# A change to a kernel

A Trainium2 kernel in raw Bass. Each change is traced through the code before it is run; then its result is given, and at the end why.

## The inputs

From the reference program:

~~~python
kernel_name = 'mk_decoder_postln_d1_seqx_r8_f940e2'
~~~

The reference program's inputs, by name, type and shape:

~~~text
x: float32 [16, 128, 256]
fside_S2_0: float32 [128]
ctx_2048: float32 [16, 128, 256]
L0_attn_wq: float32 [256, 256]
L0_attn_wk: float32 [256, 256]
L0_attn_wv: float32 [256, 256]
L0_attn_wo: float32 [256, 256]
L0_attn_fq1_w: float32 [16, 16]
L0_attn_fq1_b: float32 [16]
L0_attn_fq2_w: float32 [16, 16]
L0_attn_fq2_b: float32 [16]
L0_attn_fk1_w: float32 [16, 16]
L0_attn_fk1_b: float32 [16]
L0_attn_fk2_w: float32 [16, 16]
L0_attn_fk2_b: float32 [16]
L0_attn_norm_w: float32 [16]
L0_xattn_k: float32 [16, 256]
L0_ffn_gate_W_packed: int32 [2048, 128]
L0_ffn_gate_scales: float32 [2048, 8]
L0_ffn_up_W_packed: int32 [2048, 128]
L0_ffn_up_scales: float32 [2048, 8]
L0_ffn_down_W_packed: int32 [256, 1024]
L0_ffn_down_scales: float32 [256, 64]
~~~

## The kernel

This version passes the check below. Parts that the changes do not touch are left out, as marked.

~~~python
import concourse.bass as bass
from concourse import mybir
from contextlib import ExitStack
F32 = mybir.dt.float32
F32R = mybir.dt.float32r
I32 = mybir.dt.int32
ALU = mybir.AluOpType
ACT = mybir.ActivationFunctionType
AX = mybir.AxisListType
P = 128
B, S, D = 16, 128, 256
H, DK = 16, 16
NB = 4
G = B // NB
T = NB * S
KT = D // P
HT = 8
CH, CI = 16, 8
F = 2048
NT = F // P
QC = 256
NQ = F // QC
LN_EPS = 1e-5
RMS_EPS = 1e-5
def count(eng, sem, per_group, g, k):
    value = per_group * g + k
    if isinstance(value, int) and value <= 0:
        return
    eng.wait_ge(sem, value)
def decoder_layer(nc, x, xT, ctx, ctxT, wq, wk, wvT, woT, fT, bias, skip, toep,
# ... lines 31 to 36 left out
    with ExitStack() as stack:
        def sb(name, shape, dt=F32):
            return stack.enter_context(nc.sbuf_tensor(name, shape, dt))
        def sem(name):
            return stack.enter_context(nc.semaphore(name))
# ... lines 42 to 44 left out
        ffn_hi = sb("ffn_hi", [P, 3, 2, F], F32R)
        ffn_lo = sb("ffn_lo", [P, 3, 2, F], F32R)
        toep_sb = sb("toep_sb", [P, CH, 2 * P])
        ident = sb("ident", [P, P])
        causal = sb("causal", [P, P])
        head_one = sb("head_one", [P, HT, DK])
        head_mean = sb("head_mean", [P, P])
        skip_mat = sb("skip_mat", [P, CH, CI])
        head_sel = sb("head_sel", [P, HT])
        f_small = sb("f_small", [P, 4, DK])
        b_small = sb("b_small", [P, 6])
        skip_sb = sb("skip_sb", [P, 1])
        minus_half = sb("minus_half", [P, 1])
        act_bias = sb("act_bias", [P, 3])
        xT_sb = sb("xT_sb", [P, KT, T])
        x1T_sb = sb("x1T_sb", [P, KT, T])
        conv_sb = sb("conv_sb", [P, KT, NB, S])
        x_sb = sb("x_sb", [P, NB, D])
        ctxT_sb = sb("ctxT_sb", [P, KT, T])
        gate_q = sb("gate_q", [P, 2, T])
        o_sb = gate_q
        qT_sb = sb("qT_sb", [P, KT, T])
        ms_sb = qT_sb
        kT_sb = sb("kT_sb", [P, KT, T])
        prod_sb = kT_sb
        sc_sb = sb("sc_sb", [P, 2, 4, P])
        v_sb = sb("v_sb", [P, NB, HT, 3 * DK])
        ctx_sb = sb("ctx_sb", [P, NB, D])
        ve = sb("ve", [P, 3, NB])
        st = sb("st", [P, 3, NB, 6])
        mv = sb("mv", [P, 3, NB, 2])
        x2_sb = sb("x2_sb", [P, NB, D])
        qbd = sb("qbd", [P, 4, T])
        kv_sb = qbd[:, 0:2, :]
        z_sb = qbd[:, 2:4, :]
        psum = [stack.enter_context(nc.psum_tensor(f"bank{i}", [P, T], F32)) for i in range(8)]
        fb = psum[0:4]
        gate_ps, up_ps = psum[4], psum[5]
        down_ps = psum[6:8]
        def sems(*names):
            return [sem(n) for n in names]
        ld_fold, ld_wo, ld_toep, ld_small, ld_xT, ld_x, ld_ctxT, ld_ctx, stored = sems(
            "ld_fold", "ld_wo", "ld_toep", "ld_small", "ld_xT", "ld_x", "ld_ctxT", "ld_ctx", "stored")
        ld_w = sems("ld_w_even", "ld_w_odd")
        fold_mm, proj_mm, v_mm, s_mm, o_mm, ms_mm, wo_mm, x1T_mm = sems(
            "fold_mm", "proj_mm", "v_mm", "s_mm", "o_mm", "ms_mm", "wo_mm", "x1T_mm")
        y_mm, cT_mm, skip_mm, x2T_mm, gate_mm, up_mm, down_mm = sems(
            "y_mm", "cT_mm", "skip_mm", "x2T_mm", "gate_mm", "up_mm", "down_mm")
        fold_ready, q2_ready, v_ready, sq_ready, ms_ready, x1T_ready = sems(
            "fold_ready", "q2_ready", "v_ready", "sq_ready", "ms_ready", "x1T_ready")
        x2hi_ready, gelu_ready, ihi_ready, relu_ready, whi_ready = sems(
            "x2hi_ready", "gelu_ready", "ihi_ready", "relu_ready", "whi_ready")
        dve_const, bd_ready, qk_ready, qbd_ready, sm_ready, on_ready, z_ready, conv_ready = sems(
            "dve_const", "bd_ready", "qk_ready", "qbd_ready", "sm_ready", "on_ready", "z_ready", "conv_ready")
        half_ready, sk_ready, x2lo_ready, inter_ready = sems(
            "half_ready", "sk_ready", "x2lo_ready", "inter_ready")
        code_ready, sign_ready, scale_ready, sum4_ready, wlo_ready = sems(
            "code_ready", "sign_ready", "scale_ready", "sum4_ready", "wlo_ready")
        y_ready, st_ready, mv_ready, ve_ready, ln_ready = (
            sems(*[f"{n}{i}" for i in (1, 2, 3)]) for n in ("y_ready", "st_ready", "mv_ready", "ve_ready", "ln_ready"))
        x1_ready, x2_ready, res_ready = ln_ready
        filled, const_ready, pool_mask, rms_ready, kv_ready, prod_ready, ilo_ready, sum6_ready, deq_ready = sems(
# ... lines 107 to 109 left out
        with ExitStack() as early:
            def sbe(name, shape, dt=F32):
                return early.enter_context(nc.sbuf_tensor(name, shape, dt))
# ... lines 113 to 130 left out
        def channels(tile, kt, h):
            return tile[:, kt, :].rearrange("p (b c) -> p b c", c=S)[:, :, h * CI:(h + 1) * CI]
        def pairs(tile, i):
            return tile[:, i, :].rearrange("p (k b j i) -> p k b j i", k=KT, b=NB, i=CI)
        units = [(m, c) for m in range(3) for c in range(NQ)]
        NU = 2 * len(units)
        UPS = -(-NU // NT)
        packed = [(gate_p, gate_s), (up_p, up_s), (down_p, down_s)]
        slots = [[] for _ in range(NT)]
        slots[0] = [("proj", 0), ("proj", 1)]
        slots[1] = [("proj", 2), ("proj", 3), ("qbd", 0)]
        slots[2] = [("vproj", 0), ("proj", 4), ("proj", 5)]
        slots[3] = [("vproj", 1), ("proj", 6), ("proj", 7)]
        scores = [("score", u) for u in range(16)]
        slots[4] = scores[0:4] + [("qbd", 1)]
        slots[5] = scores[4:8] + [("qbd", 2)]
        slots[6] = scores[8:12] + [("qbd", 3)]
        slots[7] = scores[12:16] + [("score", 16), ("rms", 0)]
        slots[8] = [("rms", 1), ("outproj", 0), ("outproj", 1)]
        slots[9] = [("x1T", 0)]
        slots[10] = [("conv", h) for h in range(0, 3)]
        slots[11] = [("conv", h) for h in range(3, 6)]
        slots[12] = [("conv", h) for h in range(6, 9)]
        slots[13] = [("conv", h) for h in range(9, 12)]
        slots[14] = [("conv", h) for h in range(12, 15)]
        slots[15] = [("conv", 15)]
        def run(stages, g, slot):
            for name, k in slots[slot]:
                if name in stages:
                    stages[name](g, k)
        def schedule(eng, front, finish, ffn, tail, unpack):
            for s in range(NT):
                for n in range(UPS * s, UPS * (s + 1)):
                    unpack(n)
                run(front, 0, s)
            for n in range(UPS * NT, NU + 2):
                unpack(n)
            finish(0)
            with eng.Fori(1, G) as g:
                for s in range(NT):
                    ffn(g - 1, s)
                    run(front, g, s)
                tail(g - 1)
                finish(g)
            for s in range(NT):
                ffn(G - 1, s)
            tail(G - 1)
        block = stack.enter_context(nc.Block())
        @block.sync
        def _(sp):
            def load(g):
                tok, seq = (g * T, g * NB) if isinstance(g, int) else (sp.snap(g * T), sp.snap(g * NB))
                count(sp, proj_mm, 8, g, 0)
                sp.dma_start(xT_sb[:], xT_v[:, :, bass.ds(tok, T)]).then_inc(ld_xT, 16)
                if isinstance(g, int):
                    sp.wait_ge(fold_mm, 4)
                count(sp, z_ready, 16, g, 0)
                sp.dma_start(ctxT_sb[:], ctxT_v[:, :, bass.ds(tok, T)]).then_inc(ld_ctxT, 16)
                count(sp, x2_ready, NB, g, 0)
                sp.dma_start(x_sb[:], x_v[:, bass.ds(seq, NB), :]).then_inc(ld_x, 16)
                sp.dma_start(ctx_sb[:], ctx_v[:, bass.ds(seq, NB), :]).then_inc(ld_ctx, 16)
            def store(g):
                at = sp.snap(g * NB) if not isinstance(g, int) else g * NB
                count(sp, res_ready, NB, g, NB)
                sp.dma_start(out_v[:, bass.ds(at, NB), :], x2_sb[:]).then_inc(stored, 16)
            sp.dma_start(f_small[:], fT.rearrange("n p e -> p n e")).then_inc(ld_small, 16)
            sp.dma_start(b_small[:, 0:5], bias).then_inc(ld_small, 16)
            sp.dma_start(skip_sb[:], skip).then_inc(ld_small, 16)
            sp.dma_start(raw_wq, wq.rearrange("(k p) n -> p k n", p=P)).then_inc(ld_fold, 16)
            sp.dma_start(raw_wk, wk.rearrange("(k p) n -> p k n", p=P)).then_inc(ld_fold, 16)
            sp.dma_start(wv_sb[:], wvT.rearrange("(k p) n -> p k n", p=P)).then_inc(ld_wo, 16)
            sp.dma_start(wo_sb[:], woT.rearrange("(k p) n -> p k n", p=P)).then_inc(ld_wo, 16)
            load(0)
            sp.dma_start(toep_sb[:], toep.rearrange("h p n -> p h n")).then_inc(ld_toep, 16)
            with sp.Fori(1, G) as g:
                load(g)
                store(g - 1)
            store(G - 1)
            sp.wait_ge(stored, 16 * G)
        @block.gpsimd
        def _(pool):
            def fetch(u):
                m, c = units[u]
                codes, scales = packed[m]
                pool.dma_start(raw_w[:, u % 2, :], codes[:, c * QC:(c + 1) * QC]).then_inc(ld_w[u % 2], 16)
                src = scales[:, c * QC:(c + 1) * QC].unsqueeze(1).broadcast_to([HT, P // HT, QC])
                pool.dma_start(raw_s[:, u % 2, :], src).then_inc(ld_w[u % 2], 16)
            fetch(0)
            fetch(1)
            nc.gpsimd.memset(ident[:], 0.0).then_inc(filled, 1)
            nc.gpsimd.memset(causal[:], 1.0).then_inc(filled, 1)
            nc.gpsimd.memset(head_one[:], 1.0).then_inc(filled, 1)
            nc.gpsimd.memset(skip_mat[:], 1.0).then_inc(filled, 1)
            nc.gpsimd.memset(minus_half[:], -0.5).then_inc(filled, 1)
            nc.gpsimd.memset(v_sb[:], 0.0).then_inc(filled, 1)
            nc.gpsimd.memset(act_bias[:, 0:1], RMS_EPS).then_inc(filled, 1)
            nc.gpsimd.memset(act_bias[:, 1:2], -0.5).then_inc(filled, 1)
            nc.gpsimd.memset(act_bias[:, 2:3], -1.5).then_inc(filled, 1)
            pool.wait_ge(filled, 9)
            masks = ((head_one, HT, DK), (skip_mat, CH, CI))
            for tile, n, w in masks:
                nc.gpsimd.affine_select(out=tile[:], in_=tile[:], compare_op=ALU.is_ge, fill=0.0, base=0,
                                        pattern=[[-w, n], [0, w]], channel_multiplier=1).then_inc(pool_mask, 1)
            pool.wait_ge(pool_mask, 2)
            for tile, n, w in masks:
                nc.gpsimd.affine_select(out=tile[:], in_=tile[:], compare_op=ALU.is_ge, fill=0.0, base=w - 1,
# ... lines 237 to 239 left out
            nc.gpsimd.affine_select(out=causal[:], in_=causal[:], compare_op=ALU.is_ge, fill=0.0,
                                    base=0, pattern=[[1, P]], channel_multiplier=-1).then_inc(const_ready, 1)
            def unpack(step):
                n = step - 1
                if n < 0 or n >= NU:
                    return
                pool.wait_ge(relu_ready, 2 * n + 2)
                pool.wait_ge(sum4_ready, n + 1)
                nc.gpsimd.tensor_tensor(relu6[:, n % 2], relu4[:, n % 2], relu6[:, n % 2], ALU.subtract)\
                    .then_inc(sum6_ready, 1)
                pool.wait_ge(sum6_ready, n + 1)
                pool.wait_ge(scale_ready, n + 1)
                if n >= 2:
                    pool.wait_ge(whi_ready, n - 1)
                    pool.wait_ge(wlo_ready, n - 1)
                nc.gpsimd.tensor_tensor(weight[:, n % 2], relu6[:, n % 2], sgn_scale[:, n % 2], ALU.mult)\
                    .then_inc(deq_ready, 1)
                if n % 2 and n // 2 + 2 < len(units):
                    fetch(n // 2 + 2)
            def rms(g, mt):
                count(pool, ms_ready, 2, g, mt + 1)
                nc.gpsimd.tensor_tensor(ms_sb[:, mt, :], ms_sb[:, mt, :], minus_half[:].broadcast_to([P, T]),
                                        ALU.pow).then_inc(rms_ready, 1)
            def rstd(g, ln):
                count(pool, ve_ready[ln], 2, g, 2)
                nc.gpsimd.tensor_tensor(ve[:, ln, :], ve[:, ln, :], minus_half[:].broadcast_to([P, NB]),
                                        ALU.pow).then_inc(rstd_ready[ln], 1)
            def outproj(g, j):
                if j == 1:
                    rstd(g, 0)
            def x1T(g, _):
                count(pool, x1_ready, NB, g, NB)
                count(pool, ld_ctx, 16, g, 16)
                count(pool, s_mm, 16, g, 16)
                nc.gpsimd.tensor_tensor(prod_sb[:].rearrange("p k t -> p (k t)"),
                                        x_sb[:].rearrange("p b f -> p (b f)"),
                                        ctx_sb[:].rearrange("p b f -> p (b f)"), ALU.mult).then_inc(prod_ready, 1)
            def conv(g, h):
                if h == 0:
                    count(pool, ld_ctxT, 16, g, 16)
                    count(pool, x1T_ready, 2, g, 2)
                    count(pool, s_mm, 16, g, 16)
                if h >= 2:
                    count(pool, y_mm, 16, g, h - 1)
                for kt in range(KT):
                    v_i = channels(x1T_sb, kt, h).unsqueeze(2).broadcast_to([P, NB, CI, CI])
                    c_j = channels(ctxT_sb, kt, h).unsqueeze(3).broadcast_to([P, NB, CI, CI])
                    nc.gpsimd.tensor_tensor(pairs(kv_sb, h % 2)[:, kt], v_i, c_j, ALU.mult).then_inc(kv_ready, 1)
            def finish(g):
                rstd(g, 1)
            def ffn(g, n):
                count(pool, ihi_ready, NT, g, n + 1)
                if n >= 2:
                    count(pool, down_mm, NT, g, n - 1)
                nc.gpsimd.tensor_tensor(inter_lo[:, n % 2, :], inter[:], inter_hi[:, n % 2, :].bitcast(F32),
                                        ALU.subtract).then_inc(ilo_ready, 1)
            def tail(g):
                rstd(g, 2)
            schedule(pool, {"rms": rms, "outproj": outproj, "x1T": x1T, "conv": conv}, finish, ffn, tail, unpack)
        @block.scalar
        def _(act):
            for i in range(4):
                act.wait_ge(fold_mm, i + 1)
                nc.scalar.activation(fold_w[:, i].rearrange("p k n -> p (k n)"), fb[i][:, :], ACT.Copy)\
                    .then_inc(fold_ready, 1)
            act.wait_ge(filled, 9)
            act.wait_ge(bd_ready, 1)
            def unpack(n):
                if n < NU:
                    act.wait_ge(code_ready, n + 1)
                    if n >= 2:
                        act.wait_ge(sum6_ready, n - 1)
                    nc.scalar.activation(relu4[:, n % 2], code[:, n % 2], ACT.Relu, bias=act_bias[:, 1:2],
                                         scale=0.125)\
                        .then_inc(relu_ready, 1)
                    if n >= 2:
                        act.wait_ge(deq_ready, n - 1)
                    nc.scalar.activation(relu6[:, n % 2], code[:, n % 2], ACT.Relu, bias=act_bias[:, 2:3],
                                         scale=0.25).then_inc(relu_ready, 1)
                if 1 <= n <= NU:
                    act.wait_ge(deq_ready, n)
                    (m, c), w = units[(n - 1) // 2], (n - 1) % 2
                    nc.scalar.activation(ffn_hi[:, m, w, c * QC:(c + 1) * QC], weight[:, (n - 1) % 2], ACT.Copy)\
                        .then_inc(whi_ready, 1)
            def proj(g, p):
                if p % 2:
                    return
                is_q = p % 4 == 0
                count(act, proj_mm, 8, g, p + 1)
                count(act, qk_ready, 4, g, p // 2 - 1)
                if p < 4:
                    count(act, wo_mm, 2, g, 0)
                nc.scalar.activation(gate_q[:, (p // 2) % 2, :], fb[0][:, :], ACT.Identity,
                                     scale=DK ** -0.5 if is_q else 1.0,
                                     bias=b_small[:, 5:6] if is_q else b_small[:, 3:4]).then_inc(q2_ready, 1)
            def vproj(g, j):
                count(act, v_mm, 2, g, j + 1)
                count(act, o_mm, 16, g, 0)
                nc.scalar.activation(
                    v_sb[:, 2 * j:2 * j + 2].rearrange("p b t (w e) -> p (b t) w e", e=DK)[:, :, 0:3:2, :],
                    fb[2 + j][:, :].rearrange("p (n w e) -> p n w e", w=2, e=DK), ACT.Copy).then_inc(v_ready, 1)
            def rms(g, mt):
                count(act, o_mm, 16, g, 8 * mt + 8)
                count(act, qbd_ready, 4, g, 4)
                nc.scalar.activation(ms_sb[:, mt, :], fb[2 + mt][:, :], ACT.Square).then_inc(sq_ready, 1)
                count(act, ms_mm, 2, g, mt + 1)
                nc.scalar.activation(ms_sb[:, mt, :], fb[mt][:, :], ACT.Identity, bias=act_bias[:, 0:1])\
                    .then_inc(ms_ready, 1)
            def x1T(g, _):
                for j in range(KT):
                    count(act, x1T_mm, 2, g, j + 1)
                    nc.scalar.activation(x1T_sb[:, j, :], fb[2 + j][:, :], ACT.Copy).then_inc(x1T_ready, 1)
            def finish(g):
                if isinstance(g, int):
                    act.wait_ge(wlo_ready, NU)
                count(act, up_mm, NT, g, 0)
                for w in range(2):
                    count(act, x2T_mm, 2, g, w + 1)
                    nc.scalar.activation(x2T_hi[:, w, :], fb[w][:, :], ACT.Copy).then_inc(x2hi_ready, 1)
            def ffn(g, n):
                count(act, gate_mm, NT, g, n + 1)
                count(act, ilo_ready, NT, g, n)
                nc.scalar.activation(inter[:], gate_ps[:, :], ACT.Gelu_apprx_tanh).then_inc(gelu_ready, 1)
                count(act, inter_ready, NT, g, n + 1)
                if n >= 2:
                    count(act, down_mm, NT, g, n - 1)
                nc.scalar.activation(inter_hi[:, n % 2, :], inter[:], ACT.Copy).then_inc(ihi_ready, 1)
            schedule(act, {"proj": proj, "vproj": vproj, "rms": rms, "x1T": x1T}, finish, ffn, lambda g: None, unpack)
        @block.vector
        def _(dve):
            dve.wait_ge(ld_small, 48)
            dve.wait_ge(const_ready, 4)
            for i in range(4):
                nc.vector.tensor_tensor(f_bd[:, i, :].rearrange("p (h e) -> p h e", e=DK), head_one[:],
                                        f_small[:, i, :].unsqueeze(1).broadcast_to([P, HT, DK]), ALU.mult)\
                    .then_inc(dve_const, 1)
            nc.vector.tensor_scalar(head_mean[:], head_one[:].rearrange("p h e -> p (h e)"), 1.0 / DK, None,
                                    ALU.mult).then_inc(dve_const, 1)
            nc.vector.tensor_copy(head_sel[:], head_one[:, :, 0]).then_inc(dve_const, 1)
            nc.vector.tensor_scalar(skip_mat[:], skip_mat[:], skip_sb[:, 0:1], None, ALU.mult).then_inc(dve_const, 1)
            nc.vector.tensor_scalar(b_small[:, 5:6], b_small[:, 1:2], DK ** -0.5, None, ALU.mult).then_inc(bd_ready, 1)
            dve.wait_ge(ld_wo, 32)
            nc.vector.tensor_scalar(wo_sb[:], wo_sb[:], b_small[:, 4:5], None, ALU.mult).then_inc(dve_const, 1)
            dve.wait_ge(dve_const, 8)
            def unpack(n):
                if n < NU:
                    u, w = n // 2, n % 2
                    dve.wait_ge(ld_w[u % 2], 32 * (u // 2 + 1))
                    if n >= 2:
                        dve.wait_ge(relu_ready, 2 * n - 2)
                        dve.wait_ge(deq_ready, n - 1)
                    nc.vector.tensor_scalar(code[:, n % 2], raw_w[:, u % 2], 4 * w, 7, ALU.logical_shift_right,
                                            ALU.bitwise_and).then_inc(code_ready, 1)
                    if n:
                        dve.wait_ge(scale_ready, n)
                    nc.vector.tensor_scalar(sign[:], raw_w[:, u % 2], 4 * w, 8, ALU.logical_shift_right,
                                            ALU.bitwise_and).then_inc(sign_ready, 1)
                    dve.wait_ge(sign_ready, n + 1)
                    nc.vector.scalar_tensor_tensor(sgn_scale[:, n % 2], sign[:], 4.0, raw_s[:, u % 2],
                                                   ALU.subtract, ALU.mult).then_inc(scale_ready, 1)
                if 1 <= n <= NU:
                    q = n - 1
                    dve.wait_ge(relu_ready, 2 * q + 1)
                    nc.vector.scalar_tensor_tensor(relu4[:, q % 2], code[:, q % 2], -0.125, relu4[:, q % 2],
                                                   ALU.mult, ALU.subtract).then_inc(sum4_ready, 1)
                if n >= 2:
                    q = n - 2
                    (m, c), w = units[q // 2], q % 2
                    dve.wait_ge(whi_ready, q + 1)
                    nc.vector.tensor_tensor(ffn_lo[:, m, w, c * QC:(c + 1) * QC], weight[:, q % 2],
                                            ffn_hi[:, m, w, c * QC:(c + 1) * QC].bitcast(F32), ALU.subtract)\
                        .then_inc(wlo_ready, 1)
            def proj(g, p):
# ... lines 413 to 421 left out
                nc.vector.scalar_tensor_tensor((qT_sb if is_q else kT_sb)[:, mt, :], fb[1][:, :],
                                               b_small[:, 0:1] if is_q else b_small[:, 2:3],
                                               gate_q[:, (p // 2) % 2, :], ALU.add, ALU.mult).then_inc(qk_ready, 1)
            def spread(g, u):
                mt, hc = u // 2, u % 2
                count(dve, qk_ready, 4, g, 2 * mt + 1)
                count(dve, s_mm, 16, g, 4 * u)
                count(dve, y_mm, 16, g, 0)
                count(dve, conv_ready, 16, g, 0)
                for k in range(4):
                    h = 4 * hc + k
                    last = nc.vector.tensor_scalar(qbd[:, k, :], qT_sb[:, mt, :], head_sel[:, h:h + 1], None, ALU.mult)
                last.then_inc(qbd_ready, 1)
            def score(g, u):
                if u == 16:
                    return
                count(dve, s_mm, 16, g, u + 1)
                count(dve, o_mm, 16, g, u - 1)
                nc.vector.tensor_tensor(sc_sb[:, u % 2], fb[u % 2][:, :].rearrange("p (h c) -> p h c", c=P),
                                        causal[:].unsqueeze(1).broadcast_to([P, 4, P]), ALU.mult).then_inc(sm_ready, 1)
            def rms(g, mt):
                count(dve, rms_ready, 2, g, mt + 1)
                count(dve, qk_ready, 4, g, 4)
                count(dve, ms_mm, 2, g, mt + 1)
                nc.vector.tensor_tensor(o_sb[:, mt, :], fb[2 + mt][:, :], ms_sb[:, mt, :], ALU.mult)\
                    .then_inc(on_ready, 1)
            def stats(g, ln, tile, j):
                for b in (2 * j, 2 * j + 1):
                    if b == 0:
                        count(dve, ln_ready[ln], NB, g, 0)
                    if b == 2:
                        count(dve, st_ready[ln], NB, g, 2)
                    nc.vector.bn_stats(st[:, ln, b, :], tile[:, b, :]).then_inc(st_ready[ln], 1)
                if j == 0:
                    return
                for b in (0, 1):
                    nc.vector.bn_aggr(mv[:, ln, b, :], st[:, ln, b, :]).then_inc(mv_ready[ln], 1)
                count(dve, st_ready[ln], NB, g, 4)
                count(dve, mv_ready[ln], NB, g, 2)
                nc.vector.tensor_scalar(ve[:, ln, 0:2], mv[:, ln, 0:2, 1], LN_EPS, None, ALU.add).then_inc(ve_ready[ln], 1)
                for b in (2, 3):
                    nc.vector.bn_aggr(mv[:, ln, b, :], st[:, ln, b, :]).then_inc(mv_ready[ln], 1)
            def normalise(g, ln, tile, into):
                count(dve, mv_ready[ln], NB, g, NB)
                nc.vector.tensor_scalar(ve[:, ln, 2:4], mv[:, ln, 2:4, 1], LN_EPS, None, ALU.add).then_inc(ve_ready[ln], 1)
                count(dve, rstd_ready[ln], 1, g, 1)
                for b in range(NB):
                    nc.vector.tensor_scalar(into[:, b, :], tile[:, b, :], mv[:, ln, b, 0:1], ve[:, ln, b:b + 1],
                                            ALU.subtract, ALU.mult).then_inc(ln_ready[ln], 1)
            def outproj(g, j):
                count(dve, wo_mm, 2, g, j + 1)
                count(dve, ld_x, 16, g, 16)
                both = x_sb[:, 2 * j:2 * j + 2].rearrange("p b f -> p (b f)")
                nc.vector.tensor_tensor(both, fb[j][:, :], both, ALU.add).then_inc(y_ready[0], 1)
                count(dve, y_ready[0], 2, g, j + 1)
                stats(g, 0, x_sb, j)
                if j == 1:
                    normalise(g, 0, x_sb, x_sb)
# ... lines 480 to 493 left out
            def finish(g):
# ... lines 495 to 508 left out
                for w in range(2):
                    count(dve, x2hi_ready, 2, g, w + 1)
                    nc.vector.tensor_tensor(x2T_lo[:, w, :], fb[w][:, :], x2T_hi[:, w, :].bitcast(F32), ALU.subtract)\
                        .then_inc(x2lo_ready, 1)
            def ffn(g, n):
                count(dve, up_mm, NT, g, n + 1)
                count(dve, gelu_ready, NT, g, n + 1)
                nc.vector.tensor_tensor(inter[:], up_ps[:, :], inter[:], ALU.mult).then_inc(inter_ready, 1)
            def tail(g):
                count(dve, down_mm, NT, g, NT)
                for j in range(2):
                    both = x2_sb[:, 2 * j:2 * j + 2].rearrange("p b f -> p (b f)")
                    nc.vector.tensor_tensor(both, down_ps[j][:, :], both, ALU.add).then_inc(y_ready[2], 1)
                    count(dve, y_ready[2], 2, g, j + 1)
                    stats(g, 2, x2_sb, j)
                normalise(g, 2, x2_sb, x2_sb)
            schedule(dve, {"proj": proj, "qbd": spread, "score": score, "rms": rms, "outproj": outproj, "conv": conv},
                     finish, ffn, tail, unpack)
        @block.tensor
        def _(pe):
            pe.wait_ge(ld_fold, 32)
            pe.wait_ge(dve_const, 8)
            for i in range(4):
                raw = raw_wq if i < 2 else raw_wk
                for kt in range(KT):
                    for mt in range(KT):
                        at = kt * D + mt * P
                        last = nc.tensor.matmul(fb[i][:, at:at + P], raw[:, mt, kt * P:(kt + 1) * P], f_bd[:, i, :],
                                                start=True, stop=True)
                last.then_inc(fold_mm, 1)
            pe.wait_ge(ld_wo, 32)
            def proj(g, p):
                mt, is_k, first = p // 4, p % 4 // 2, p % 2
                if p == 0:
                    count(pe, ld_xT, 16, g, 16)
                    count(pe, x2lo_ready, 2, g, 0)
                    if isinstance(g, int):
                        pe.wait_ge(fold_ready, 4)
                if first:
                    count(pe, qk_ready, 4, g, p // 2)
# ... lines 549 to 555 left out
            def vproj(g, j):
                if j == 0:
                    count(pe, half_ready, 2, g, 0)
                for b in (2 * j, 2 * j + 1):
                    for kt in range(KT):
                        last = nc.tensor.matmul(fb[2 + j][:, (b % 2) * D:(b % 2 + 1) * D],
                                                xT_sb[:, kt, b * S:(b + 1) * S], wv_sb[:, kt, :],
                                                start=kt == 0, stop=kt == KT - 1)
                last.then_inc(v_mm, 1)
            def score(g, u):
                if u < 16:
# ... lines 567 to 572 left out
                    nc.tensor.matmul(fb[u % 2][:, :].rearrange("p (h c) -> p h c", c=P),
                                     kT_sb[:, mt, b * S:(b + 1) * S], qbd[:, :, b * S:(b + 1) * S],
                                     start=True, stop=True).then_inc(s_mm, 1)
                if u >= 1:
                    u -= 1
# ... lines 578 to 580 left out
                    for k in range(4):
                        pair, odd = (4 * hc + k) // 2, k % 2
                        last = nc.tensor.matmul(fb[2 + mt][32 * pair:32 * pair + 32, b * S:(b + 1) * S],
                                                v_sb[:, b, 4 * mt + pair, DK * odd:DK * odd + 2 * DK],
                                                sc_sb[:, u % 2, k, :], start=odd == 0, stop=odd == 1)
                    last.then_inc(o_mm, 1)
            def rms(g, mt):
                count(pe, sm_ready, 16, g, 16)
                count(pe, sq_ready, 2, g, mt + 1)
                nc.tensor.matmul(fb[mt][:, :], head_mean[:], ms_sb[:, mt, :], start=True, stop=True).then_inc(ms_mm, 1)
            def outproj(g, j):
                count(pe, on_ready, 2, g, 2)
                count(pe, ms_ready, 2, g, 2)
                for b in (2 * j, 2 * j + 1):
                    for kt in range(KT):
                        last = nc.tensor.matmul(fb[j][:, (b % 2) * D:(b % 2 + 1) * D],
                                                o_sb[:, kt, b * S:(b + 1) * S], wo_sb[:, kt, :],
                                                start=kt == 0, stop=kt == KT - 1)
                last.then_inc(wo_mm, 1)
            def x1T(g, _):
                count(pe, x1_ready, NB, g, NB)
                for j in range(KT):
                    for b in range(NB):
                        last = nc.tensor.transpose(fb[2 + j][:, b * S:(b + 1) * S], x_sb[:, b, j * P:(j + 1) * P],
                                                   ident[:])
                    last.then_inc(x1T_mm, 1)
            def conv(g, h):
                if h == 0 and isinstance(g, int):
                    pe.wait_ge(ld_toep, 16)
                count(pe, kv_ready, 32, g, 2 * h + 2)
                if h >= 2:
                    count(pe, z_ready, 16, g, h - 1)
                n = NB * CI * CI
                diag, off = toep_sb[:, h, 0:P], toep_sb[:, h, P:2 * P]
                kv = kv_sb[:, h % 2, :]
                nc.tensor.matmul(fb[h % 2][:, 0:n], diag, kv[:, 0:n], start=True, stop=True)
                nc.tensor.matmul(fb[h % 2][:, n:2 * n], off, kv[:, 0:n], start=True, stop=False)
                nc.tensor.matmul(fb[h % 2][:, n:2 * n], diag, kv[:, n:2 * n], start=False, stop=True).then_inc(y_mm, 1)
            def finish(g):
                count(pe, prod_ready, 1, g, 1)
                for j in range(2):
                    count(pe, z_ready, 16, g, 16)
                    nc.tensor.matmul(fb[j][:, :], skip_mat[:].rearrange("p h i -> p (h i)"), prod_sb[:, j, :],
                                     start=True, stop=True).then_inc(skip_mm, 1)
                count(pe, conv_ready, 16, g, 16)
                for j in range(2):
                    for b in (2 * j, 2 * j + 1):
                        for lt in range(KT):
                            at = (b % 2) * D + lt * P
                            last = nc.tensor.transpose(fb[2 + j][:, at:at + P], conv_sb[:, lt, b, :], ident[:])
                    last.then_inc(cT_mm, 1)
                count(pe, x2_ready, NB, g, NB)
                for w in range(2):
                    for b in range(NB):
                        last = nc.tensor.transpose(fb[w][:, b * S:(b + 1) * S], x2_sb[:, b, w::2], ident[:])
                    last.then_inc(x2T_mm, 1)
            def split_mm(ps, w_hi, w_lo, x_hi, x_lo, start, stop):
                nc.tensor.matmul(ps, w_hi, x_lo, start=start, stop=False, skip_group_check=True)
                nc.tensor.matmul(ps, w_lo, x_hi, start=False, stop=False, skip_group_check=True)
                return nc.tensor.matmul(ps, w_hi, x_hi, start=False, stop=stop, skip_group_check=True)
            def down(g, n):
                count(pe, ihi_ready, NT, g, n + 1)
                count(pe, ilo_ready, NT, g, n + 1)
                if n == 0:
                    count(pe, y_ready[2], 2, g, 0)
                cols = slice(n // 2 * D, (n // 2 + 1) * D)
                for b in range(NB):
                    toks = slice(b * S, (b + 1) * S)
                    last = split_mm(down_ps[b // 2][:, (b % 2) * D:(b % 2 + 1) * D],
                                    inter_hi[:, n % 2, toks], inter_lo[:, n % 2, toks],
                                    ffn_hi[:, 2, n % 2, cols], ffn_lo[:, 2, n % 2, cols],
                                    n == 0 and b % 2 == 0, n == NT - 1)
                last.then_inc(down_mm, 1)
            def ffn(g, n):
                if n == 0:
                    count(pe, x2hi_ready, 2, g, 2)
                    count(pe, x2lo_ready, 2, g, 2)
                cols = slice(n * P, (n + 1) * P)
                for m, ps, free, done in ((0, gate_ps, gelu_ready, gate_mm), (1, up_ps, inter_ready, up_mm)):
                    count(pe, free, NT, g, n)
                    for w in range(2):
                        last = split_mm(ps[:, :], ffn_hi[:, m, w, cols], ffn_lo[:, m, w, cols],
                                        x2T_hi[:, w, :], x2T_lo[:, w, :], w == 0, w == 1)
                    last.then_inc(done, 1)
                if n >= 1:
                    down(g, n - 1)
            def tail(g):
                down(g, NT - 1)
            schedule(pe, {"proj": proj, "vproj": vproj, "score": score, "rms": rms, "outproj": outproj, "x1T": x1T,
                          "conv": conv}, finish, ffn, tail, lambda n: None)
def kernel(**inputs):
    import numpy as np
    import concourse.bacc as bacc
    from concourse.bass_utils import run_bass_kernel_spmd
    a = {name.removeprefix("L0_"): np.asarray(v) for name, v in inputs.items()}
    heads = HT
    taps = a["xattn_k"]
    padded = np.concatenate([np.zeros((CH, P - 1), taps.dtype), taps], axis=1)
    toep = padded[:, P - 1 + np.arange(2 * P)[None, :] - np.arange(P)[:, None]]
    def by_input(packed):
        t = packed.reshape(NT // 2, P, 2, -1).transpose(3, 0, 2, 1)
        return t.reshape(t.shape[0], -1)
    def down_rows(packed):
        t = packed.T.reshape(NT // 2, -1, D).transpose(1, 0, 2)
        return t.reshape(t.shape[0], -1)
    arrays = {
        "x": a["x"],
        "xT": a["x"].transpose(2, 0, 1).reshape(D, B * S),
        "ctx": a["ctx_2048"],
        "ctxT": a["ctx_2048"].transpose(2, 0, 1).reshape(D, B * S),
        "wq": a["attn_wq"],
        "wk": a["attn_wk"],
        "wvT": a["attn_wv"].T,
        "woT": a["attn_wo"].T,
        "fT": np.stack([np.tile(a[f"attn_{n}_w"].T, (heads, 1)) for n in ("fq1", "fq2", "fk1", "fk2")]),
        "bias": np.stack([np.tile(a[n], heads) for n in ("attn_fq1_b", "attn_fq2_b", "attn_fk1_b", "attn_fk2_b",
                                                         "attn_norm_w")], axis=1),
        "skip": a["fside_S2_0"].reshape(P, 1),
        "toep": toep,
        "gate_p": by_input(a["ffn_gate_W_packed"]),
        "gate_s": by_input(a["ffn_gate_scales"]),
        "up_p": by_input(a["ffn_up_W_packed"]),
        "up_s": by_input(a["ffn_up_scales"]),
        "down_p": down_rows(a["ffn_down_W_packed"]),
        "down_s": down_rows(a["ffn_down_scales"]),
    }
    arrays = {n: np.ascontiguousarray(v) for n, v in arrays.items()}
    nc = bacc.Bacc("TRN2", target_bir_lowering=False, num_devices=1)
    aps = {n: nc.dram_tensor(f"in_{n}", v.shape, mybir.dt.from_np(v.dtype), kind="ExternalInput").ap()
           for n, v in arrays.items()}
    out = nc.dram_tensor("out_0", (B, S, D), F32, kind="ExternalOutput").ap()
    decoder_layer(nc, **aps, out=out)
    r = run_bass_kernel_spmd(nc, [{f"in_{n}": v for n, v in arrays.items()}], core_ids=[0])
    return r.results[0]["out_0"]
~~~

## The check

Each version is built for the chip and then run in the instruction-level simulator with its race detector on. The run must end, and the outputs must be finite and agree with the reference within bounds. A version can fail by a data race, a semaphore race, a deadlock, NaN or inf, wrong values, a read of memory that it has not written, or a refusal by the build. The simulator fills memory that was never written with NaN and refuses most reads of bytes that still belong to an earlier tile.

## Change 1, to the kernel above

~~~diff
--- before.py
+++ after.py
@@ -48,14 +48,13 @@
         ident = sb("ident", [P, P])
         causal = sb("causal", [P, P])
         head_one = sb("head_one", [P, HT, DK])
-        head_mean = sb("head_mean", [P, P])
         skip_mat = sb("skip_mat", [P, CH, CI])
         head_sel = sb("head_sel", [P, HT])
         f_small = sb("f_small", [P, 4, DK])
         b_small = sb("b_small", [P, 6])
         skip_sb = sb("skip_sb", [P, 1])
         minus_half = sb("minus_half", [P, 1])
-        act_bias = sb("act_bias", [P, 3])
+        act_bias = sb("act_bias", [P, 2])
         xT_sb = sb("xT_sb", [P, KT, T])
         x1T_sb = sb("x1T_sb", [P, KT, T])
         conv_sb = sb("conv_sb", [P, KT, NB, S])
@@ -64,12 +63,13 @@
         gate_q = sb("gate_q", [P, 2, T])
         o_sb = gate_q
         qT_sb = sb("qT_sb", [P, KT, T])
-        ms_sb = qT_sb
+        rms_sb = qT_sb
         kT_sb = sb("kT_sb", [P, KT, T])
-        prod_sb = kT_sb
+        fac_sb = prod_sb = kT_sb
         sc_sb = sb("sc_sb", [P, 2, 4, P])
         v_sb = sb("v_sb", [P, NB, HT, 3 * DK])
         ctx_sb = sb("ctx_sb", [P, NB, D])
+        inv_rms = sb("inv_rms", [P, NB * H])
         ve = sb("ve", [P, 3, NB])
         st = sb("st", [P, 3, NB, 6])
         mv = sb("mv", [P, 3, NB, 2])
@@ -86,18 +86,18 @@
         ld_fold, ld_wo, ld_toep, ld_small, ld_xT, ld_x, ld_ctxT, ld_ctx, stored = sems(
             "ld_fold", "ld_wo", "ld_toep", "ld_small", "ld_xT", "ld_x", "ld_ctxT", "ld_ctx", "stored")
         ld_w = sems("ld_w_even", "ld_w_odd")
-        fold_mm, proj_mm, v_mm, s_mm, o_mm, ms_mm, wo_mm, x1T_mm = sems(
-            "fold_mm", "proj_mm", "v_mm", "s_mm", "o_mm", "ms_mm", "wo_mm", "x1T_mm")
+        fold_mm, proj_mm, v_mm, s_mm, o_mm, ms_mm, rT_mm, wo_mm, x1T_mm = sems(
+            "fold_mm", "proj_mm", "v_mm", "s_mm", "o_mm", "ms_mm", "rT_mm", "wo_mm", "x1T_mm")
         y_mm, cT_mm, skip_mm, x2T_mm, gate_mm, up_mm, down_mm = sems(
             "y_mm", "cT_mm", "skip_mm", "x2T_mm", "gate_mm", "up_mm", "down_mm")
-        fold_ready, q2_ready, v_ready, sq_ready, ms_ready, x1T_ready = sems(
-            "fold_ready", "q2_ready", "v_ready", "sq_ready", "ms_ready", "x1T_ready")
+        fold_ready, q2_ready, v_ready, sq_ready, wide_ready, rT_ready, x1T_ready = sems(
+            "fold_ready", "q2_ready", "v_ready", "sq_ready", "wide_ready", "rT_ready", "x1T_ready")
         x2hi_ready, gelu_ready, ihi_ready, relu_ready, whi_ready = sems(
             "x2hi_ready", "gelu_ready", "ihi_ready", "relu_ready", "whi_ready")
         dve_const, bd_ready, qk_ready, qbd_ready, sm_ready, on_ready, z_ready, conv_ready = sems(
             "dve_const", "bd_ready", "qk_ready", "qbd_ready", "sm_ready", "on_ready", "z_ready", "conv_ready")
-        half_ready, sk_ready, x2lo_ready, inter_ready = sems(
-            "half_ready", "sk_ready", "x2lo_ready", "inter_ready")
+        ms_ready, half_ready, sk_ready, x2lo_ready, inter_ready = sems(
+            "ms_ready", "half_ready", "sk_ready", "x2lo_ready", "inter_ready")
         code_ready, sign_ready, scale_ready, sum4_ready, wlo_ready = sems(
             "code_ready", "sign_ready", "scale_ready", "sum4_ready", "wlo_ready")
         y_ready, st_ready, mv_ready, ve_ready, ln_ready = (
@@ -145,15 +145,15 @@
         slots[4] = scores[0:4] + [("qbd", 1)]
         slots[5] = scores[4:8] + [("qbd", 2)]
         slots[6] = scores[8:12] + [("qbd", 3)]
-        slots[7] = scores[12:16] + [("score", 16), ("rms", 0)]
-        slots[8] = [("rms", 1), ("outproj", 0), ("outproj", 1)]
-        slots[9] = [("x1T", 0)]
-        slots[10] = [("conv", h) for h in range(0, 3)]
-        slots[11] = [("conv", h) for h in range(3, 6)]
-        slots[12] = [("conv", h) for h in range(6, 9)]
-        slots[13] = [("conv", h) for h in range(9, 12)]
-        slots[14] = [("conv", h) for h in range(12, 15)]
-        slots[15] = [("conv", 15)]
+        slots[7] = scores[12:16] + [("score", 16), ("square", 0), ("square", 1)]
+        slots[8] = [("rms", 0)]
+        slots[9] = [("outproj", 0), ("outproj", 1)]
+        slots[10] = [("x1T", 0)]
+        slots[11] = [("conv", h) for h in range(0, 4)]
+        slots[12] = [("conv", h) for h in range(4, 7)]
+        slots[13] = [("conv", h) for h in range(7, 10)]
+        slots[14] = [("conv", h) for h in range(10, 13)]
+        slots[15] = [("conv", h) for h in range(13, 16)]
         def run(stages, g, slot):
             for name, k in slots[slot]:
                 if name in stages:
@@ -223,10 +223,9 @@
             nc.gpsimd.memset(skip_mat[:], 1.0).then_inc(filled, 1)
             nc.gpsimd.memset(minus_half[:], -0.5).then_inc(filled, 1)
             nc.gpsimd.memset(v_sb[:], 0.0).then_inc(filled, 1)
-            nc.gpsimd.memset(act_bias[:, 0:1], RMS_EPS).then_inc(filled, 1)
-            nc.gpsimd.memset(act_bias[:, 1:2], -0.5).then_inc(filled, 1)
-            nc.gpsimd.memset(act_bias[:, 2:3], -1.5).then_inc(filled, 1)
-            pool.wait_ge(filled, 9)
+            nc.gpsimd.memset(act_bias[:, 0:1], -0.5).then_inc(filled, 1)
+            nc.gpsimd.memset(act_bias[:, 1:2], -1.5).then_inc(filled, 1)
+            pool.wait_ge(filled, 8)
             masks = ((head_one, HT, DK), (skip_mat, CH, CI))
             for tile, n, w in masks:
                 nc.gpsimd.affine_select(out=tile[:], in_=tile[:], compare_op=ALU.is_ge, fill=0.0, base=0,
@@ -256,9 +255,9 @@
                     .then_inc(deq_ready, 1)
                 if n % 2 and n // 2 + 2 < len(units):
                     fetch(n // 2 + 2)
-            def rms(g, mt):
-                count(pool, ms_ready, 2, g, mt + 1)
-                nc.gpsimd.tensor_tensor(ms_sb[:, mt, :], ms_sb[:, mt, :], minus_half[:].broadcast_to([P, T]),
+            def rms(g, _):
+                count(pool, ms_ready, 1, g, 1)
+                nc.gpsimd.tensor_tensor(inv_rms[:], inv_rms[:], minus_half[:].broadcast_to([P, NB * H]),
                                         ALU.pow).then_inc(rms_ready, 1)
             def rstd(g, ln):
                 count(pool, ve_ready[ln], 2, g, 2)
@@ -302,19 +301,19 @@
                 act.wait_ge(fold_mm, i + 1)
                 nc.scalar.activation(fold_w[:, i].rearrange("p k n -> p (k n)"), fb[i][:, :], ACT.Copy)\
                     .then_inc(fold_ready, 1)
-            act.wait_ge(filled, 9)
+            act.wait_ge(filled, 8)
             act.wait_ge(bd_ready, 1)
             def unpack(n):
                 if n < NU:
                     act.wait_ge(code_ready, n + 1)
                     if n >= 2:
                         act.wait_ge(sum6_ready, n - 1)
-                    nc.scalar.activation(relu4[:, n % 2], code[:, n % 2], ACT.Relu, bias=act_bias[:, 1:2],
+                    nc.scalar.activation(relu4[:, n % 2], code[:, n % 2], ACT.Relu, bias=act_bias[:, 0:1],
                                          scale=0.125)\
                         .then_inc(relu_ready, 1)
                     if n >= 2:
                         act.wait_ge(deq_ready, n - 1)
-                    nc.scalar.activation(relu6[:, n % 2], code[:, n % 2], ACT.Relu, bias=act_bias[:, 2:3],
+                    nc.scalar.activation(relu6[:, n % 2], code[:, n % 2], ACT.Relu, bias=act_bias[:, 1:2],
                                          scale=0.25).then_inc(relu_ready, 1)
                 if 1 <= n <= NU:
                     act.wait_ge(deq_ready, n)
@@ -338,13 +337,19 @@
                 nc.scalar.activation(
                     v_sb[:, 2 * j:2 * j + 2].rearrange("p b t (w e) -> p (b t) w e", e=DK)[:, :, 0:3:2, :],
                     fb[2 + j][:, :].rearrange("p (n w e) -> p n w e", w=2, e=DK), ACT.Copy).then_inc(v_ready, 1)
-            def rms(g, mt):
+            def square(g, mt):
                 count(act, o_mm, 16, g, 8 * mt + 8)
-                count(act, qbd_ready, 4, g, 4)
-                nc.scalar.activation(ms_sb[:, mt, :], fb[2 + mt][:, :], ACT.Square).then_inc(sq_ready, 1)
-                count(act, ms_mm, 2, g, mt + 1)
-                nc.scalar.activation(ms_sb[:, mt, :], fb[mt][:, :], ACT.Identity, bias=act_bias[:, 0:1])\
-                    .then_inc(ms_ready, 1)
+                count(act, qbd_ready, 4, g, 2 * mt + 2)
+                nc.scalar.activation(rms_sb[:, mt, :], fb[2 + mt][:, :], ACT.Square).then_inc(sq_ready, 1)
+            def rms(g, _):
+                count(act, ms_mm, 2, g, 2)
+                count(act, rms_ready, 1, g, 1)
+                nc.scalar.activation(rms_sb[:].rearrange("p k (n e) -> p (k n) e", e=DK),
+                                     inv_rms[:].unsqueeze(2).broadcast_to([P, NB * H, DK]), ACT.Copy)\
+                    .then_inc(wide_ready, 1)
+                for mt in range(KT):
+                    count(act, rT_mm, 2, g, mt + 1)
+                    nc.scalar.activation(fac_sb[:, mt, :], fb[mt][:, :], ACT.Copy).then_inc(rT_ready, 1)
             def x1T(g, _):
                 for j in range(KT):
                     count(act, x1T_mm, 2, g, j + 1)
@@ -358,13 +363,14 @@
                     nc.scalar.activation(x2T_hi[:, w, :], fb[w][:, :], ACT.Copy).then_inc(x2hi_ready, 1)
             def ffn(g, n):
                 count(act, gate_mm, NT, g, n + 1)
-                count(act, ilo_ready, NT, g, n)
+                if n:
+                    count(act, ilo_ready, NT, g, n)
                 nc.scalar.activation(inter[:], gate_ps[:, :], ACT.Gelu_apprx_tanh).then_inc(gelu_ready, 1)
                 count(act, inter_ready, NT, g, n + 1)
                 if n >= 2:
                     count(act, down_mm, NT, g, n - 1)
                 nc.scalar.activation(inter_hi[:, n % 2, :], inter[:], ACT.Copy).then_inc(ihi_ready, 1)
-            schedule(act, {"proj": proj, "vproj": vproj, "rms": rms, "x1T": x1T}, finish, ffn, lambda g: None, unpack)
+            schedule(act, {"proj": proj, "vproj": vproj, "square": square, "rms": rms, "x1T": x1T}, finish, ffn, lambda g: None, unpack)
         @block.vector
         def _(dve):
             dve.wait_ge(ld_small, 48)
@@ -373,14 +379,12 @@
                 nc.vector.tensor_tensor(f_bd[:, i, :].rearrange("p (h e) -> p h e", e=DK), head_one[:],
                                         f_small[:, i, :].unsqueeze(1).broadcast_to([P, HT, DK]), ALU.mult)\
                     .then_inc(dve_const, 1)
-            nc.vector.tensor_scalar(head_mean[:], head_one[:].rearrange("p h e -> p (h e)"), 1.0 / DK, None,
-                                    ALU.mult).then_inc(dve_const, 1)
             nc.vector.tensor_copy(head_sel[:], head_one[:, :, 0]).then_inc(dve_const, 1)
             nc.vector.tensor_scalar(skip_mat[:], skip_mat[:], skip_sb[:, 0:1], None, ALU.mult).then_inc(dve_const, 1)
             nc.vector.tensor_scalar(b_small[:, 5:6], b_small[:, 1:2], DK ** -0.5, None, ALU.mult).then_inc(bd_ready, 1)
             dve.wait_ge(ld_wo, 32)
             nc.vector.tensor_scalar(wo_sb[:], wo_sb[:], b_small[:, 4:5], None, ALU.mult).then_inc(dve_const, 1)
-            dve.wait_ge(dve_const, 8)
+            dve.wait_ge(dve_const, 7)
             def unpack(n):
                 if n < NU:
                     u, w = n // 2, n % 2
@@ -439,15 +443,18 @@
                 count(dve, o_mm, 16, g, u - 1)
                 nc.vector.tensor_tensor(sc_sb[:, u % 2], fb[u % 2][:, :].rearrange("p (h c) -> p h c", c=P),
                                         causal[:].unsqueeze(1).broadcast_to([P, 4, P]), ALU.mult).then_inc(sm_ready, 1)
-            def rms(g, mt):
-                count(dve, rms_ready, 2, g, mt + 1)
+            def rms(g, _):
+                count(dve, ms_mm, 2, g, 2)
+                nc.vector.tensor_scalar(inv_rms[:], fb[0][:, 0:NB * H], 1.0 / DK, RMS_EPS, ALU.mult, ALU.add)\
+                    .then_inc(ms_ready, 1)
                 count(dve, qk_ready, 4, g, 4)
-                count(dve, ms_mm, 2, g, mt + 1)
-                nc.vector.tensor_tensor(o_sb[:, mt, :], fb[2 + mt][:, :], ms_sb[:, mt, :], ALU.mult)\
-                    .then_inc(on_ready, 1)
+                for mt in range(KT):
+                    count(dve, rT_ready, 2, g, mt + 1)
+                    nc.vector.tensor_tensor(o_sb[:, mt, :], fb[2 + mt][:, :], fac_sb[:, mt, :], ALU.mult)\
+                        .then_inc(on_ready, 1)
             def stats(g, ln, tile, j):
                 for b in (2 * j, 2 * j + 1):
-                    if b == 0:
+                    if b == 0 and ln < 2:
                         count(dve, ln_ready[ln], NB, g, 0)
                     if b == 2:
                         count(dve, st_ready[ln], NB, g, 2)
@@ -527,7 +534,7 @@
         @block.tensor
         def _(pe):
             pe.wait_ge(ld_fold, 32)
-            pe.wait_ge(dve_const, 8)
+            pe.wait_ge(dve_const, 7)
             for i in range(4):
                 raw = raw_wq if i < 2 else raw_wk
                 for kt in range(KT):
@@ -584,13 +591,24 @@
                                                 v_sb[:, b, 4 * mt + pair, DK * odd:DK * odd + 2 * DK],
                                                 sc_sb[:, u % 2, k, :], start=odd == 0, stop=odd == 1)
                     last.then_inc(o_mm, 1)
-            def rms(g, mt):
+            def square(g, mt):
                 count(pe, sm_ready, 16, g, 16)
                 count(pe, sq_ready, 2, g, mt + 1)
-                nc.tensor.matmul(fb[mt][:, :], head_mean[:], ms_sb[:, mt, :], start=True, stop=True).then_inc(ms_mm, 1)
+                for b in range(NB):
+                    at = b * H + mt * HT
+                    last = nc.tensor.matmul(fb[0][:, at:at + HT], rms_sb[:, mt, b * S:(b + 1) * S], head_sel[:],
+                                            start=True, stop=True)
+                last.then_inc(ms_mm, 1)
+            def rms(g, _):
+                count(pe, wide_ready, 1, g, 1)
+                wide = rms_sb[:].rearrange("p k t -> p (k t)")
+                for mt in range(KT):
+                    for b in range(NB):
+                        at = b * D + mt * P
+                        last = nc.tensor.transpose(fb[mt][:, b * S:(b + 1) * S], wide[:, at:at + P], ident[:])
+                    last.then_inc(rT_mm, 1)
             def outproj(g, j):
                 count(pe, on_ready, 2, g, 2)
-                count(pe, ms_ready, 2, g, 2)
                 for b in (2 * j, 2 * j + 1):
                     for kt in range(KT):
                         last = nc.tensor.matmul(fb[j][:, (b % 2) * D:(b % 2 + 1) * D],
@@ -641,8 +659,6 @@
             def down(g, n):
                 count(pe, ihi_ready, NT, g, n + 1)
                 count(pe, ilo_ready, NT, g, n + 1)
-                if n == 0:
-                    count(pe, y_ready[2], 2, g, 0)
                 cols = slice(n // 2 * D, (n // 2 + 1) * D)
                 for b in range(NB):
                     toks = slice(b * S, (b + 1) * S)
@@ -657,7 +673,8 @@
                     count(pe, x2lo_ready, 2, g, 2)
                 cols = slice(n * P, (n + 1) * P)
                 for m, ps, free, done in ((0, gate_ps, gelu_ready, gate_mm), (1, up_ps, inter_ready, up_mm)):
-                    count(pe, free, NT, g, n)
+                    if n:
+                        count(pe, free, NT, g, n)
                     for w in range(2):
                         last = split_mm(ps[:, :], ffn_hi[:, m, w, cols], ffn_lo[:, m, w, cols],
                                         x2T_hi[:, w, :], x2T_lo[:, w, :], w == 0, w == 1)
@@ -666,8 +683,8 @@
                     down(g, n - 1)
             def tail(g):
                 down(g, NT - 1)
-            schedule(pe, {"proj": proj, "vproj": vproj, "score": score, "rms": rms, "outproj": outproj, "x1T": x1T,
-                          "conv": conv}, finish, ffn, tail, lambda n: None)
+            schedule(pe, {"proj": proj, "vproj": vproj, "score": score, "square": square, "rms": rms,
+                          "outproj": outproj, "x1T": x1T, "conv": conv}, finish, ffn, tail, lambda n: None)
 def kernel(**inputs):
     import numpy as np
     import concourse.bacc as bacc
~~~

### Trace

1. Hunks in order.
   - Storage: `head_mean` (512 B per partition) goes, `act_bias` shrinks to 2 columns, `inv_rms` [P, 64] (256 B) is new. `ms_sb` becomes `rms_sb`, still `qT_sb`. `fac_sb` is a new name on `kT_sb`.
   - Semaphores: `rT_mm`, `wide_ready`, `rT_ready` are new. `ms_ready` now counts one DVE increment per group.
   - Slots: `square` 0 and 1 in slot 7, one `rms` in 8, outproj 9, x1T 10, conv 11 to 15.
   - Pool: 8 memsets, `filled` 8, pow on `inv_rms`.
   - ACT: bias columns renumbered, `square`, a new `rms`, and the `ilo_ready` wait only for n > 0.
   - DVE: `dve_const` 7, a new `rms`, and stats drops the `ln_ready` wait for ln 2.
   - PE: `square`, `rms` transposes, outproj loses `ms_ready`, down loses `y_ready[2]`, ffn waits on `free` only for n > 0.

2. Constants. `filled`: ident, causal, head_one, skip_mat, minus_half, v_sb and two act_bias columns make 8, as both waits ask. `dve_const`: four f_bd, head_sel, skip_mat and wo_sb make 7, as both waits ask. Relu biases: column 0 is -0.5 for relu4 and column 1 is -1.5 for relu6. Conv slots hold 4+3+3+3+3 = 16 entries. SBUF use falls by 260 B.

3. Square on ACT. Does it overwrite `qT_sb` that spread still reads? Square mt=0 writes `rms_sb[:, 0]`. Its readers are spreads u=0,1, and `count(act, qbd_ready, 4, g, 2 * mt + 2)` asks for 4g+2. Mt=1 asks for 4g+4, which covers u=2,3. The PSUM input `fb[2+mt]` is complete at o_mm 16g+8 or 16g+16. Both halves are guarded.

4. Square on PE. `fb[0]` held scores, and `sm_ready` 16g+16 says DVE has read them, those in `fb[1]` too. Each matmul takes lhsT [128 channels, 128 tokens] and rhs `head_sel` [128, 8], giving [128 tokens, 8] at `at = b*16 + mt*8`. Offsets are 0,16,32,48 and 8,24,40,56, so columns 0 to 63 are all written. Each is a group of one matmul with start. The Trainium skill (PSUM) says such a start clears the bank's bits and not its data, so closed neighbours survive. `ms_mm` rises by 2 per group.

5. DVE `rms` first part. After ms_mm 2g+2 it reads `fb[0][:, 0:64]`, multiplies by 1/16, adds RMS_EPS, and writes `inv_rms`. One PSUM input and an fp32 SBUF output are legal. Pool waits `ms_ready` g+1 and applies pow in place in SBUF; its operand is not in PSUM. Could the next group's write hit ACT's read of `inv_rms`? That read precedes wide_ready, then rT_mm, rT_ready, and DVE waits rT_ready 2g+2 in the same group. No.

6. ACT widening. It writes all of `rms_sb` after ms_mm 2g+2, so PE has finished reading the squares. `inv_rms` is ready by rms_ready g+1. Output is [P, 64, 16] and input is [P, 64] broadcast to [P, 64, 16]. Column j = b*16+mt*8+h lands at flat b*256+mt*128+h*16+e. PE transposes `wide[:, b*D + mt*P : +128]`, exactly channel h*16+e of half mt, into `fb[mt][:, b*128:]`. For b=3, mt=1 that is 896 to 1023, the end of the 1024 columns. Layout agrees with `fb[2+mt]`.

7. Banks 0 and 1 under the transposes. DVE's read of `fb[0]` precedes ms_ready, rms_ready, wide_ready, and PE waits wide_ready g+1. ACT copies `fb[0]` after rT_mm 2g+1 while PE may write `fb[1]`, a different bank. Outproj then overwrites `fb[0]` and `fb[1]`; the removed `ms_ready` wait guarded ACT's reads of them. Now on_ready 2g+2 follows DVE's waits for rT_ready 2g+2, which ACT raises after both copies. The removed wait is replaced.

8. `fac_sb` on `kT_sb`. Readers before it are score matmuls, complete by o_mm 16 which ACT waited in square 1. DVE's original write of kT is behind those matmuls. ACT write to DVE read goes through rT_ready. Pool's `prod_sb` write in x1T waits x1_ready; DVE had waited wo_mm, behind on_ready 2, before that. The next group's writes of kT and qT come from DVE, after rT_ready 2 (hence rT_mm 2). The proj lines are partly left out; the printed chain already covers the new accesses.

9. `o_sb` on `gate_q`: DVE waits qk_ready 4g+4 before writing, so the gates are consumed. The next ACT write of gate_q waits wo_mm 2g, as before.

10. Cycle check, slot 7 to 8. PE score 16 raises o_mm 16g+16; ACT squares; PE square passes; DVE passes ms_mm; pool pow; ACT widens; PE transposes; ACT copies; DVE multiplies. PE has no wait needing a later item, and outproj is in slot 9 everywhere. Each engine does ffn(g-1, s) before its slot s items, so the slot shift makes no cycle.

11. Removed ffn waits at n=0. Could PE overwrite `gate_ps` or `up_ps` before the last gelu or product of group g-1? PE ran `tail(g-1)`, where down(g-1, 15) waits ihi_ready 16g; that copy follows inter_ready 16g, which follows gelu. Both banks are free. Could ACT's gelu overwrite `inter` while pool reads it for n=15? ACT waits gate_mm 16g+1, raised after the same down waited ilo_ready 16g. Covered.

12. Removed `y_ready[2]`. Down(g,0) runs inside ffn(g,1), after ffn(g,0) waited x2lo_ready 2g+2. DVE raises that in finish(g), after tail(g-1), where it waits y_ready[2] up to 2g. The reads of `down_ps` are finished.

13. Removed ln 2 wait. `st` reuse: normalise waits mv_ready NB(g+1), so all bn_aggr reads are done. `mv` and `ve` are last read by the normalising ops, whose completion the old wait covered. DVE runs finish(g) between tail(g-1) and tail(g). Finish rewrites `x2_sb`, whose store waits res_ready; the finish lines that would wait for `stored` are left out. From printed lines, the Vector queue is strict FIFO and many waited-on instructions lie between: finish's x2lo increments reach PE, and down_mm 16g+16 returns to DVE. A later DVE instruction has completed before stats begins, leaving only a same-engine write after long-finished reads. This is the least directly covered access, without a shown failure.

14. Semaphore reuse: wide_ready, rms_ready and ms_ready form a closed chain each group, so no increment of group g+1 can precede a wait of group g. About three more semaphores stay below the 256 on the core, of which some are reserved.

15. Weighing. No fault was traced. The riskiest new access is ACT's copy into `fac_sb` and PE's outproj reuse of `fb[0]`/`fb[1]`, closed by `count(dve, rT_ready, 2, g, mt + 1)` ahead of on_ready. The residual doubt is the ln 2 wait with its partly hidden finish. The forecast is a pass.

Verdict before the run: it passes the check (chance of passing: 88 in 100).

### Result

The version passed the check.

## Why change 1 passed

A near version deadlocked:

~~~text
DeadlockException: Deadlock detected!
simulate(): machine quiescent with 6 timeline(s) still parked — deadlock:
  Core 0: PE waits for DVE, DVE waits for PE.
  The program has branches, so an instruction said to be still to come may never run.
  Core 0: PE is stuck at I-3116 (EventSemaphore, just before kernel.py:600): sm_ready (Sem143) is 12 and must be >= 16. DVE I-1906 (TensorTensor, kernel.py:445) would add 1, but comes 1 instruction after I-1905, where DVE is stuck; 19 more instructions would add to it.
[cut]
~~~

From that version to this one:

~~~diff
--- before.py
+++ after.py
@@ -146,6 +146,5 @@
         slots[5] = scores[4:8] + [("qbd", 2)]
         slots[6] = scores[8:12] + [("qbd", 3)]
-        slots[6] += [("square", 0)]
-        slots[7] = scores[12:16] + [("score", 16), ("square", 1)]
+        slots[7] = scores[12:16] + [("score", 16), ("square", 0), ("square", 1)]
         slots[8] = [("rms", 0)]
         slots[9] = [("outproj", 0), ("outproj", 1)]
~~~

The easiest place to break is where `("square", 0)` stands in `slots`. PE's `square` first waits `count(pe, sm_ready, 16, g, 16)`, so all 16 masked scores of the group must exist. It also writes `fb[0][:, at:at + HT]`, a bank that even-numbered scores use.

`slots[7] = scores[12:16] + [("score", 16), ("square", 0), ("square", 1)]` keeps this right: PE has issued scores 12 to 15 before it waits.

The near version had `slots[6] += [("square", 0)]`. PE then reached the wait having issued only scores 0 to 11. The message agrees: `sm_ready` is 12 and must be >= 16. The next increment, DVE's I-1906, sits behind I-1905, likely `count(dve, s_mm, 16, g, u + 1)` at u = 12. That asks for `s_mm` 13, which only PE's score 12 can raise, and PE is parked in front of it.

The deciding rule comes from the code and the message: each engine issues its list in order, so a wait for a group's full count must follow that engine's own work feeding the count. After the wait, DVE has read the last scores in `fb[0]`. ACT's later copies of banks 0 and 1 in `rms` are closed by `count(dve, rT_ready, 2, g, mt + 1)` ahead of `on_ready`.

The trace in hindsight. The forecast was right. Steps 4 and 10 decided it: `sm_ready` 16g+16 covers the reads of the score banks, and PE has no wait in slots 7 and 8 that needs one of its later items. Step 10 did not name the `sm_ready` wait, whose position is what the near version shows to be critical.

Step 8 leans partly on left-out `proj` lines and step 13 on left-out `finish` lines. Step 13 left a doubt about the dropped `ln_ready` wait for ln 2; the simulator's race detector reported nothing there, which settles it for the check. The chip is not run.

To carry over. When a stage moves to an earlier slot, compare each full-group count it waits for with what the same engine has already issued at that slot, since a count fed by that engine's own later work can never be met.
